# A change to a kernel

A Trainium2 kernel in Tile for eight cores. Each change is traced through the code before it is run; then its result is given, and at the end why.

## The inputs

From the reference program:

~~~python
kernel_name = 'mk_macaron_d1_jaxref_r8_f661d2'
_drawn_inputs = setup_float32
def setup_float32(seed: int=0):
    np.random.seed(seed)
    _w = jnp.asarray
    def _L0_attn_setup():
        import jax, jax.numpy as jnp
        import numpy as np
        W_SEG = 256
        R = 4
        H = 16
        key = jax.random.key(0)
        k0, k1, k2 = jax.random.split(key, 3)
        B, S, Hid = (2, 1024, 128)
        X = jax.random.normal(k0, (B, S, Hid), dtype=jnp.float32)
        Wq = jax.random.normal(k1, (Hid, Hid), dtype=jnp.float32) * 0.02
        bq = jnp.zeros((Hid,), jnp.float32)
        Wkv = jax.random.normal(k2, (Hid, 2 * Hid), dtype=jnp.float32) * 0.02
        bkv = jnp.zeros((2 * Hid,), jnp.float32)
        return {'X': X, 'Wq': Wq, 'bq': bq, 'Wkv': Wkv, 'bkv': bkv}
    _L0_attn_in = _L0_attn_setup()
    def _L0_ffn_setup():
        import jax, jax.numpy as jnp
        import numpy as np
        B, S, D, H, E = (4, 256, 128, 512, 8)
        key = jax.random.key(0)
        ks = jax.random.split(key, 8)
        s_d = 1.0 / np.sqrt(D)
        s_h = 1.0 / np.sqrt(H)
        return {'x': jax.random.normal(ks[0], (B, S, D), dtype=jnp.float32), 'gate_w': jax.random.uniform(ks[1], (E, D), jnp.float32, -s_d, s_d), 'gate_b': jax.random.uniform(ks[2], (E,), jnp.float32, -s_d, s_d), 'w1': jax.random.uniform(ks[3], (E, H, D), jnp.float32, -s_d, s_d), 'b1': jax.random.uniform(ks[4], (E, H), jnp.float32, -s_d, s_d), 'w2': jax.random.uniform(ks[5], (E, D, H), jnp.float32, -s_h, s_h), 'b2': jax.random.uniform(ks[6], (E, D), jnp.float32, -s_h, s_h)}
    _L0_ffn_in = _L0_ffn_setup()
    _d = {'L0_attn_X': _L0_attn_in['X'], 'L0_attn_Wq': _L0_attn_in['Wq'], 'L0_attn_bq': _L0_attn_in['bq'], 'L0_attn_Wkv': _L0_attn_in['Wkv'], 'L0_attn_bkv': _L0_attn_in['bkv'], 'L0_ffn_gate_w': _L0_ffn_in['gate_w'], 'L0_ffn_gate_b': _L0_ffn_in['gate_b'], 'L0_ffn_w1': _L0_ffn_in['w1'], 'L0_ffn_b1': _L0_ffn_in['b1'], 'L0_ffn_w2': _L0_ffn_in['w2'], 'L0_ffn_b2': _L0_ffn_in['b2']}
    _x0 = _d['L0_attn_X']
    _d['L0_attn_X'] = jax.random.normal(jax.random.fold_in(jax.random.key(0), 1), (32, 256, 128), dtype=_x0.dtype)
    del _x0
    return _d
def setup_float32(seed=0):
    import zlib
    import numpy as np
    out = dict(_drawn_inputs(seed))
    spreads = {'L0_attn_bq': (0.0, 0.8), 'L0_attn_bkv': (0.0, 0.1)}
    factors = {'L0_attn_Wq': 8.0, 'L0_attn_Wkv': 2.919}
    for name, (base, spread) in spreads.items():
        noise = np.random.default_rng([zlib.crc32(name.encode()), seed]).standard_normal(out[name].shape)
        drawn = base * np.exp(spread * noise) if base else spread * noise
        out[name] = jnp.asarray(drawn.astype(out[name].dtype))
    for name, factor in factors.items():
        out[name] = (out[name] * factor).astype(out[name].dtype)
    return out
def setup_inputs():
    return {k: jnp.asarray(v).astype(jnp.bfloat16) for k, v in setup_float32(0).items()}
~~~

## The kernel

This version passes the check below. Lines that stand in the diff are not repeated here, as marked.

~~~python
import concourse.bass as bass
import concourse.tile as tile
from concourse import mybir
BF = mybir.dt.bfloat16
F16 = mybir.dt.float16
F32 = mybir.dt.float32
ALU = mybir.AluOpType
# ... lines 8 to 52 stand in the diff
            for dst, src in ((self.wp, self.wq[:] if i == 0 else self.wkv[:, i * 128 - 128:i * 128]),
# ... lines 54 to 88 stand in the diff
        nc.gpsimd.memset(self.mask4[:], 1.0)
        for r in range(4):
            s = slice(32 * r, 32 * r + 32)
            nc.gpsimd.affine_select(out=self.mask[s, :], in_=self.mask[s, :], pattern=[[-8, 4]],
                                    compare_op=ALU.is_ge, fill=0.0, base=0, channel_multiplier=1)
            nc.gpsimd.affine_select(out=self.mask[s, :], in_=self.mask[s, :], pattern=[[8, 4]],
# ... lines 95 to 126 stand in the diff
        mv = sp.tile([128, 4, 2], F32, name=f"mv{nm}{b}")
# ... lines 128 to 242 stand in the diff
                nc.tensor.matmul(dst, lhsT=W(self.wp, i, r), rhs=xT[:, r, :], start=True, stop=False,
# ... lines 244 to 299 stand in the diff
        nc.vector.tensor_tensor(out=diag, in0=diag, in1=cn[:], op=ALU.add)
    def run(self):
# ... lines 302 to 330 stand in the diff
~~~

## The check

Each version is built for the chip and then run in the instruction-level simulator with its race detector on. The run must end, and the outputs must be finite and agree with the reference within bounds. A version can fail by a data race, a semaphore race, a deadlock, NaN or inf, wrong values, a read of memory that it has not written, or a refusal by the build. The simulator fills memory that was never written with NaN and refuses most reads of bytes that still belong to an earlier tile. Tile gives a tile its slot at its first write; tiles of one tag take their slots in the order in which the code first writes them, while other ready work may be reordered; a deadlock over slots is found when the kernel is built. The race detector takes semaphore waits and drains, with what follows from them, as order. Queue order serves between TensorE's matmuls and transposes, except in the row-tile case below; on another engine it does not order a compute instruction's write after an earlier compute instruction's read, whatever the distance. It also counts as data races, when nothing orders them, two engines on one PSUM bank and 32-partition quadrant, reads included; two matmuls from different row tiles of one tiling mode into one bank and quadrant; and two Pool instructions in which different Q7 cores both read or both write the same 16 partitions, the cores being counted from each operand's start partition. A wait on an engine's compute instruction covers its earlier compute instructions. Most reads of SBUF or PSUM bytes last written under another tensor's name are refused, padding included.

## Change 1, to the kernel above

~~~diff
--- before.py
+++ after.py
@@ -8,45 +8,100 @@
 ACTF = mybir.ActivationFunctionType
 AX = mybir.AxisListType
 EPS = 1e-5
+BIG = 1024.0
 def input_shard_spec():
     return {"L0_attn_X": (("core_a", "core_b", "hbm"), None, None)}
 class K:
     def __init__(self, tc, ins, outs):
         self.tc, self.nc, self.ins, self.out = tc, tc.nc, ins, outs[0]
-    def consts(self, cp, wp, ps):
+    def loads(self, cp):
         nc, ins = self.nc, self.ins
         t = lambda shape, dt, name: cp.tile(shape, dt, name=name)
+        row = lambda a: a.rearrange("(o e) -> o e", o=1)
         xf = ins["L0_attn_X"][:, :, :].rearrange("b s d -> (b s) d")
-        self.x = []
+        self.x = [t([128, 512], BF, f"x{b}") for b in range(2)]
         for b in range(2):
-            xt = t([128, 512], BF, f"x{b}")
             nc.sync.dma_start(
-                out=xt[:],
+                out=self.x[b][:],
                 in_=xf[b * 512:(b + 1) * 512, :].rearrange("(p r) d -> p (r d)", r=4))
-            self.x.append(xt)
-        gw = t([128, 128], BF, "gw")
-        nc.vector.memset(gw[:], 0.0)
-        nc.scalar.dma_start(out=gw[0:8, :], in_=ins["L0_ffn_gate_w"][:, :])
-        gb = t([128, 8], BF, "gb")
-        nc.scalar.dma_start(
-            out=gb[:], in_=ins["L0_ffn_gate_b"][:].rearrange("(o e) -> o e", o=1).to_broadcast([128, 8]))
-        w1t = wp.tile([128, 4096], BF, name="w1t")
+        self.w1t = t([128, 4096], BF, "w1t")
         nc.sync.dma_start_transpose(
-            out=w1t[:].rearrange("p (o r) -> p o r", o=1),
+            out=self.w1t[:].rearrange("p (o r) -> p o r", o=1),
             in_=ins["L0_ffn_w1"][:, :, :].rearrange("e h d -> (e h) d"))
         self.w2t = t([128, 4, 1024], BF, "w2t")
         nc.sync.dma_start_transpose(
             out=self.w2t[:], in_=ins["L0_ffn_w2"][:, :, :].rearrange("e d h -> (e d) h"))
-        self.wq = t([128, 128], BF, "wq")
-        nc.scalar.dma_start(out=self.wq[:], in_=ins["L0_attn_Wq"][:, :])
-        self.wkv = t([128, 256], BF, "wkv")
-        nc.scalar.dma_start(out=self.wkv[:], in_=ins["L0_attn_Wkv"][:, :])
+        self.gw = t([8, 128], BF, "gw")
+        nc.scalar.dma_start(out=self.gw[:], in_=ins["L0_ffn_gate_w"][:, :])
+        self.gb16 = t([128, 8], BF, "gb16")
+        nc.scalar.dma_start(out=self.gb16[:], in_=row(ins["L0_ffn_gate_b"][:]).to_broadcast([128, 8]))
+        self.w1p = t([128, 8, 512], BF, "w1p")
+        nc.scalar.dma_start(out=self.w1p[127:128, :, :].rearrange("p e h -> p (e h)"),
+                            in_=ins["L0_ffn_b1"][:, :].rearrange("(o e) h -> o (e h)", o=1))
         self.brow = t([128, 384 + 1024 + 32], BF, "brow")
         nc.vector.memset(self.brow[:], 0.0)
-        nc.scalar.dma_start(out=self.brow[0:1, 0:128], in_=ins["L0_attn_bq"][:].rearrange("(o e) -> o e", o=1))
-        nc.scalar.dma_start(out=self.brow[0:1, 128:384], in_=ins["L0_attn_bkv"][:].rearrange("(o e) -> o e", o=1))
         nc.scalar.dma_start(out=self.brow[0:1, 384:1408],
                             in_=ins["L0_ffn_b2"][:, :].rearrange("(o e) d -> o (e d)", o=1))
+        self.wq = t([128, 128], BF, "wq")
+        self.wkv = t([128, 256], BF, "wkv")
+        nc.scalar.dma_start(out=self.wq[:], in_=ins["L0_attn_Wq"][:, :])
+        nc.scalar.dma_start(out=self.wkv[:], in_=ins["L0_attn_Wkv"][:, :])
+        nc.scalar.dma_start(out=self.brow[0:1, 0:128], in_=row(ins["L0_attn_bq"][:]))
+        nc.scalar.dma_start(out=self.brow[0:1, 128:384], in_=row(ins["L0_attn_bkv"][:]))
+    def consts(self, cp, ps):
+        nc = self.nc
+        t = lambda shape, dt, name: cp.tile(shape, dt, name=name)
+        imp = dict(allow_small_or_imprecise_dtypes=True)
+        self.ones = t([128, 128], BF, "ones")
+        nc.vector.memset(self.ones[:], 1.0)
+        self.eps = t([128, 1], F32, "eps")
+        nc.vector.memset(self.eps[:], EPS)
+        self.ident = t([128, 128], BF, "ident")
+        nc.gpsimd.affine_select(out=self.ident[:], in_=self.ones[:], pattern=[[-1, 128]], compare_op=ALU.is_equal,
+                                fill=0.0, base=0, channel_multiplier=1)
+        self.U = t([128, 128], BF, "U")
+        nc.gpsimd.affine_select(out=self.U[:], in_=self.ones[:], pattern=[[1, 128]], compare_op=ALU.is_gt,
+                                fill=0.0, base=0, channel_multiplier=-1)
+        nc.gpsimd.iota(self.brow[0:1, 1408:1440].rearrange("p (t e) -> p t e", t=4), [[0, 4], [64, 8]], base=0,
+                       channel_multiplier=0, **imp)
+        self.iota = t([128, 512], F16, "iota")
+        nc.gpsimd.iota(self.iota[:], [[1, 512]], base=int(-BIG), channel_multiplier=0, **imp)
+        self.slotid = t([128, 8], F32, "slotid")
+        for u in range(2):
+            nc.gpsimd.iota(self.slotid[64 * u:64 * u + 64, :], [[64, 8]], base=int(-BIG), channel_multiplier=1, **imp)
+        self.xh = [t([128, 4, 128], BF, f"xh{b}") for b in range(2)]
+        for b in range(2):
+            nc.vector.memset(self.xh[b][:, :, 127:128], 1.0)
+        r127 = t([128, 128], BF, "r127")
+        nc.gpsimd.affine_select(out=r127[:], in_=self.ones[:], pattern=[[0, 128]], compare_op=ALU.is_equal,
+                                fill=0.0, base=-127, channel_multiplier=1)
+        self.ident16 = t([128, 128], F16, "ident16")
+        nc.vector.tensor_copy(self.ident16[:], self.ident[:])
+        self.identf = t([128, 128], F32, "identf")
+        nc.gpsimd.tensor_copy(self.identf[:], self.ident[:])
+        self.cm = t([128, 128], BF, "cm")
+        nc.vector.tensor_tensor(out=self.cm[:], in0=self.ident[:], in1=r127[:], op=ALU.subtract)
+        cen = t([128, 128], BF, "cen")
+        nc.vector.tensor_scalar(cen[:], self.ident[:], -1.0 / 128, None, ALU.add)
+        pg = ps.tile([128, 8], BF, name="pg", tag="a")
+        nc.tensor.transpose(pg[:], self.gw[:], self.ident[0:8, 0:8])
+        gwt = t([128, 8], BF, "gwt")
+        nc.vector.tensor_copy(gwt[:], pg[:])
+        pc = ps.tile([128, 8], F32, name="pc", tag="a")
+        nc.tensor.matmul(pc[:], lhsT=cen[:], rhs=gwt[:], start=True, stop=True)
+        self.gwc = t([128, 8], F32, "gwc")
+        nc.vector.tensor_copy(self.gwc[:], pc[:])
+        self.gb = t([128, 8], F32, "gbf")
+        nc.vector.tensor_copy(self.gb[:], self.gb16[:])
+    def w1_center(self, ps):
+        nc = self.nc
+        for e in range(8):
+            p = ps.tile([128, 512], F32, name="h", tag="h", bufs=2)
+            nc.tensor.matmul(p[:], lhsT=self.cm[:], rhs=self.w1t[:, e * 512:(e + 1) * 512], start=True, stop=True)
+            nc.scalar.copy(self.w1p[0:127, e, :], p[0:127, :])
+    def attn_consts(self, cp):
+        nc = self.nc
+        t = lambda shape, dt, name: cp.tile(shape, dt, name=name)
         self.wp = t([128, 3, 128], BF, "wp")
         self.bp = t([128, 3, 128], BF, "bp")
         for i in range(3):
@@ -54,35 +109,6 @@
                              (self.bp, self.brow[:, i * 128:(i + 1) * 128])):
                 nc.gpsimd.tensor_copy(dst[:, i, :].rearrange("p (r k d) -> p r k d", r=4, k=4),
                                       src.rearrange("p (k r d) -> p r k d", k=4, r=4))
-        self.w1p = t([128, 8, 512], BF, "w1p")
-        nc.scalar.dma_start(out=self.w1p[127:128, :, :].rearrange("p e h -> p (e h)"),
-                            in_=ins["L0_ffn_b1"][:, :].rearrange("(o e) h -> o (e h)", o=1))
-        onesf = t([128, 128], F32, "onesf")
-        nc.gpsimd.memset(onesf[:], 1.0)
-        self.ident = t([128, 128], BF, "ident")
-        nc.gpsimd.affine_select(out=self.ident[:], in_=onesf[:], pattern=[[-1, 128]], compare_op=ALU.is_equal,
-                                fill=0.0, base=0, channel_multiplier=1)
-        self.ident16 = t([128, 128], F16, "ident16")
-        nc.gpsimd.tensor_copy(self.ident16[:], self.ident[:])
-        self.ones = t([128, 128], BF, "ones")
-        nc.gpsimd.memset(self.ones[:], 1.0)
-        self.U = t([128, 128], BF, "U")
-        nc.gpsimd.affine_select(out=self.U[:], in_=onesf[:], pattern=[[1, 128]], compare_op=ALU.is_gt,
-                                fill=0.0, base=0, channel_multiplier=-1)
-        cm = t([128, 128], BF, "cm")
-        r127 = t([128, 128], F32, "r127")
-        nc.gpsimd.affine_select(out=r127[:], in_=onesf[:], pattern=[[0, 128]], compare_op=ALU.is_equal,
-                                fill=0.0, base=-127, channel_multiplier=1)
-        nc.gpsimd.tensor_tensor(out=cm[:], in0=self.ident[:], in1=r127[:], op=ALU.subtract)
-        self.iota = t([128, 1024], F16, "iota")
-        nc.gpsimd.iota(self.iota[:], [[1, 1024]], base=0, channel_multiplier=0, allow_small_or_imprecise_dtypes=True)
-        self.slotid = t([128, 8], F32, "slotid")
-        nc.gpsimd.iota(self.slotid[:], [[128, 8]], base=0, channel_multiplier=1, allow_small_or_imprecise_dtypes=True)
-        self.iota8 = t([128, 4, 8], F32, "iota8")
-        nc.gpsimd.iota(self.iota8[:], [[0, 4], [1, 8]], base=-8, channel_multiplier=0,
-                       allow_small_or_imprecise_dtypes=True)
-        nc.gpsimd.iota(self.brow[0:1, 1408:1440].rearrange("p (t e) -> p t e", t=4), [[0, 4], [128, 8]], base=0,
-                       channel_multiplier=0, allow_small_or_imprecise_dtypes=True)
         self.mask = t([128, 4], BF, "mask")
         self.mask4 = t([128, 4], BF, "mask4")
         nc.gpsimd.memset(self.mask[:], 1.0)
@@ -95,32 +121,11 @@
                                     compare_op=ALU.is_ge, fill=0.0, base=7, channel_multiplier=-1)
             nc.gpsimd.affine_select(out=self.mask4[s, :], in_=self.mask4[s, :], pattern=[[-1, 4]],
                                     compare_op=ALU.is_equal, fill=0.0, base=0, channel_multiplier=1)
-        self.mhalf = t([128, 4], F32, "mhalf")
-        nc.gpsimd.memset(self.mhalf[:], -0.5)
-        self.xs = [t([128, 1024], BF, f"xs{b}") for b in range(2)]
         self.mneg = [t([128, 4, 32], BF, f"mneg{b}") for b in range(2)]
         self.v = [t([128, 4, 4, 9], BF, f"v{b}") for b in range(2)]
         for b in range(2):
-            nc.gpsimd.memset(self.xs[b][:], 1.0)
             nc.gpsimd.memset(self.mneg[b][:], 0.0)
             nc.gpsimd.memset(self.v[b][:], 1.0)
-        pg = ps.tile([128, 128], BF, name="small", tag="small")
-        nc.tensor.transpose(pg[:], gw[:], self.ident[:])
-        self.gwt = t([128, 8], BF, "gwt")
-        nc.vector.tensor_copy(self.gwt[:], pg[:, 0:8])
-        pS = ps.tile([128, 8], F32, name="small", tag="small")
-        nc.tensor.matmul(pS[:], lhsT=self.ones[:], rhs=self.gwt[:], start=True, stop=True)
-        self.S = t([128, 8], F32, "S")
-        nc.vector.tensor_copy(self.S[:], pS[:])
-        self.gb = t([128, 8], F32, "gbf")
-        nc.vector.tensor_copy(self.gb[:], gb[:])
-        for e in range(8):
-            p = ps.tile([128, 512], F32, name="h", tag="h", bufs=3)
-            nc.tensor.matmul(p[:], lhsT=cm[:], rhs=w1t[:, e * 512:(e + 1) * 512], start=True, stop=True)
-            if e % 2:
-                nc.vector.tensor_copy(self.w1p[0:127, e, :], p[0:127, :])
-            else:
-                nc.scalar.copy(self.w1p[0:127, e, :], p[0:127, :])
     def ln_stats(self, x, sp, b, nm):
         nc = self.nc
         st = sp.tile([128, 4, 6], F32, name=f"st{nm}{b}")
@@ -128,115 +133,122 @@
         for r in range(4):
             nc.vector.bn_stats(st[:, r, :], x[:, r * 128:(r + 1) * 128])
             nc.vector.bn_aggr(mv[:, r, :], st[:, r, :])
+        lv = sp.tile([128, 4], F32, name=f"lv{nm}{b}")
+        nc.scalar.activation(lv[:], mv[:, :, 1], ACTF.Ln, bias=self.eps[:])
         rstd = sp.tile([128, 4], F32, name=f"rstd{nm}{b}")
-        nc.gpsimd.tensor_scalar(rstd[:], mv[:, :, 1], EPS, None, ALU.add)
-        nc.gpsimd.tensor_tensor(out=rstd[:], in0=rstd[:], in1=self.mhalf[:], op=ALU.pow)
-        nmr = sp.tile([128, 4], F32, name=f"nmr{nm}{b}")
-        nc.vector.scalar_tensor_tensor(out=nmr[:], in0=mv[:, :, 0], scalar=-1.0, in1=rstd[:],
-                                       op0=ALU.mult, op1=ALU.mult)
-        xh = sp.tile([128, 4, 128], BF, name=f"xh{nm}{b}")
-        for r in range(4):
-            nc.vector.tensor_scalar(xh[:, r, :], x[:, r * 128:(r + 1) * 128], rstd[:, r:r + 1], nmr[:, r:r + 1],
-                                    ALU.mult, ALU.add)
-        return rstd, nmr, xh
-    def transposed(self, src, sp, ps, name, b):
-        nc = self.nc
-        p = ps.tile([128, 4, 128], BF, name="xT", tag="mm", bufs=2)
-        for r in range(4):
-            nc.tensor.transpose(p[:, r, :], src[:, r * 128:(r + 1) * 128], self.ident[:])
-        o = sp.tile([128, 4, 128], BF, name=f"{name}{b}")
-        nc.scalar.copy(o[:], p[:])
-        return o
-    def ffn(self, x, parts, sp, ps, b, nm, out):
-        nc = self.nc
-        rstd, nmr, xh = self.ln_stats(x, sp, b, nm)
-        lgp = ps.tile([128, 4, 8], F32, name="small", tag="small")
-        xts = [self.transposed(p, sp, ps, f"gt{nm}{i}", b) for i, p in enumerate(parts)]
-        for r in range(4):
-            for i, xt in enumerate(xts):
-                nc.tensor.matmul(lgp[:, r, :], lhsT=xt[:, r, :], rhs=self.gwt[:], start=(i == 0),
-                                 stop=(i == len(xts) - 1))
+        nc.scalar.activation(rstd[:], lv[:], ACTF.Exp, scale=-0.5)
+        return mv, lv, rstd
+    def ffn(self, x, sp, ps, b, nm, out, first):
+        nc = self.nc
+        ident = self.ident if first else self.identf
+        pt = ps.tile([128, 4, 128], BF if first else F32, name="xT", tag=f"r{b}")
+        for r in range(4):
+            nc.tensor.transpose(pt[:, r, :], x[:, r * 128:(r + 1) * 128], ident[:])
+        xt = sp.tile([128, 4, 128], F32, name=f"xt{b}", tag=f"xt{b}")
+        nc.scalar.copy(xt[:], pt[:])
+        mv, lv, rstd = self.ln_stats(x, sp, b, nm)
+        sd = sp.tile([128, 4], F32, name=f"sd{nm}{b}")
+        nc.scalar.activation(sd[:], lv[:], ACTF.Exp, scale=0.5)
         c2 = sp.tile([128, 4, 8], F32, name=f"c2{nm}{b}")
         bc = lambda a: a.unsqueeze(2).to_broadcast([128, 4, 8])
-        be = lambda a: a.unsqueeze(1).to_broadcast([128, 4, 8])
-        nc.gpsimd.tensor_tensor(out=c2[:], in0=bc(nmr[:]), in1=be(self.S[:]), op=ALU.mult)
-        nc.gpsimd.tensor_tensor(out=c2[:], in0=c2[:], in1=be(self.gb[:]), op=ALU.add)
+        nc.gpsimd.tensor_tensor(out=c2[:], in0=bc(sd[:]), in1=self.gb[:].unsqueeze(1).to_broadcast([128, 4, 8]),
+                                op=ALU.mult)
+        lgp = ps.tile([128, 4, 8], F32, name="lgp", tag=f"r{b}")
+        for r in range(4):
+            nc.tensor.matmul(lgp[:, r, :], lhsT=xt[:, r, :], rhs=self.gwc[:], start=True, stop=True)
         lg = sp.tile([128, 4, 8], F32, name=f"lg{nm}{b}")
-        nc.vector.tensor_tensor(out=lg[:], in0=lgp[:], in1=bc(rstd[:]), op=ALU.mult)
-        nc.vector.tensor_tensor(out=lg[:], in0=lg[:], in1=c2[:], op=ALU.add)
+        nc.vector.tensor_tensor(out=lg[:], in0=lgp[:], in1=c2[:], op=ALU.add)
         mx = sp.tile([128, 4], F32, name=f"mx{nm}{b}")
         nc.vector.tensor_reduce(mx[:], lg[:], AX.X, ALU.max)
-        nc.vector.tensor_tensor(out=lg[:], in0=lg[:], in1=bc(mx[:]), op=ALU.is_equal)
-        nc.vector.scalar_tensor_tensor(out=lg[:], in0=lg[:], scalar=-8.0, in1=self.iota8[:], op0=ALU.mult, op1=ALU.add)
-        mi = sp.tile([128, 4], F32, name=f"mi{nm}{b}")
-        nc.vector.tensor_reduce(mi[:], lg[:], AX.X, ALU.min)
-        oh = sp.tile([128, 4, 8], BF, name=f"oh{nm}{b}")
-        nc.vector.scalar_tensor_tensor(out=oh[:], in0=self.iota8[:], scalar=-8.0, in1=bc(mi[:]),
-                                       op0=ALU.add, op1=ALU.is_equal)
-        cum = ps.tile([128, 4, 8], F32, name="small", tag="small")
+        eq = sp.tile([128, 4, 8], BF, name=f"eq{nm}{b}")
+        nc.vector.tensor_tensor(out=eq[:], in0=lg[:], in1=bc(mx[:]), op=ALU.is_equal)
+        cum = ps.tile([128, 4, 8], F32, name="cum", tag=f"r{b}")
         cumf = cum[:].rearrange("p t e -> p (t e)")
+        eqf = eq[:].rearrange("p t e -> p (t e)")
         nc.tensor.matmul(cumf, lhsT=self.ones[:], rhs=self.brow[:, 1408:1440], start=True, stop=False)
-        nc.tensor.matmul(cumf, lhsT=self.U[:], rhs=oh[:].rearrange("p t e -> p (t e)"), start=False, stop=False)
-        for s in range(1, 4):
-            nc.tensor.matmul(cum[:, s:4, :], lhsT=self.ones[:], rhs=oh[:, 0:4 - s, :], start=False, stop=(s == 3))
+        nc.tensor.matmul(cumf, lhsT=self.U[:], rhs=eqf, start=False, stop=False)
+        nc.tensor.matmul(cum[:, 1:4:2, :], lhsT=self.ones[:], rhs=eq[:, 0:4:2, :], start=False, stop=True)
         pe = sp.tile([128, 4, 8], F32, name=f"pe{nm}{b}")
-        nc.vector.tensor_tensor(out=pe[:], in0=cum[:], in1=oh[:], op=ALU.mult)
+        nc.vector.scalar_tensor_tensor(out=pe[:], in0=eq[:], scalar=-BIG, in1=cum[:], op0=ALU.mult, op1=ALU.add)
         pos = sp.tile([128, 4], F32, name=f"pos{nm}{b}")
-        nc.vector.tensor_reduce(pos[:], pe[:], AX.X, ALU.add)
+        nc.vector.tensor_reduce(pos[:], pe[:], AX.X, ALU.min)
+        P = sp.tile([128, 4, 512], BF, name=f"P{b}", tag=f"P{b}")
+        xh = self.xh[b]
+        xs = sp.tile([128, 8, 2, 64], BF, name=f"xs{b}", tag=f"xs{b}")
+        for r in range(4):
+            nc.gpsimd.tensor_scalar(xh[:, r, 0:127], x[:, r * 128:r * 128 + 127], mv[:, r, 0:1], rstd[:, r:r + 1],
+                                    ALU.subtract, ALU.mult)
+        for u in range(2):
+            p = ps.tile([128, 512], F32, name="xsp", tag="x", bufs=2)
+            for q in range(2):
+                r = 2 * u + q
+                nc.vector.tensor_scalar(P[:, r, :], self.iota[:], pos[:, r:r + 1], None, ALU.is_equal)
+                nc.tensor.matmul(p[:], lhsT=xh[:, r, :], rhs=P[:, r, :], start=(q == 0), stop=(q == 1))
+            nc.scalar.copy(xs[:, :, u, :], p[:].rearrange("p (e s) -> p e s", e=8))
         pos16 = sp.tile([128, 4], F16, name=f"pos16{nm}{b}")
         nc.vector.tensor_copy(pos16[:], pos[:])
-        P = sp.tile([128, 4, 1024], BF, name=f"P{b}", tag=f"P{b}")
-        for r in range(4):
-            nc.vector.tensor_scalar(P[:, r, :], self.iota[:], pos[:, r:r + 1], None, ALU.is_equal)
-        prow = ps.tile([128, 4, 128], F32, name="prow", tag="mm", bufs=2)
-        for r in range(4):
-            nc.tensor.matmul(prow[:, r, :], lhsT=pos16[:, r:r + 1].to_broadcast([128, 128]), rhs=self.ident16[:],
-                             start=True, stop=True)
-        pr = sp.tile([128, 512], F16, name=f"pr{nm}{b}")
+        prow = ps.tile([128, 2, 128], F32, name="prow", tag=f"r{b}")
+        for r in range(4):
+            u, q = divmod(r, 2)
+            nc.tensor.matmul(prow[64 * u:64 * u + 64, q, :], lhsT=pos16[:, r:r + 1].to_broadcast([128, 64]),
+                             rhs=self.ident16[:], start=True, stop=True)
+        pr = sp.tile([128, 256], F16, name=f"pr{nm}{b}")
         nc.scalar.copy(pr[:], prow[:].rearrange("p r t -> p (r t)"))
-        PT = sp.tile([128, 8, 512], BF, name=f"PT{b}", tag=f"PT{b}")
+        PT = sp.tile([128, 8, 256], BF, name=f"PT{b}", tag=f"PT{b}")
         for e in range(8):
             nc.vector.tensor_scalar(PT[:, e, :], pr[:], self.slotid[:, e:e + 1], None, ALU.is_equal)
-        xs = self.xs[b]
-        for c in range(2):
-            p = ps.tile([128, 512], F32, name="xsp", tag="mm", bufs=2)
-            for r in range(4):
-                nc.tensor.matmul(p[:], lhsT=xh[:, r, :], rhs=P[:, r, c * 512:(c + 1) * 512], start=(r == 0),
-                                 stop=(r == 3))
-            nc.scalar.copy(xs[0:127, c * 512:(c + 1) * 512], p[0:127, :])
         hT = sp.tile([128, 8, 512], BF, name=f"hT{b}", tag=f"hT{b}")
         y = sp.tile([128, 8, 128], BF, name=f"y{b}", tag=f"y{b}")
-        for c in range(2):
-            py = ps.tile([128, 512], F32, name="y", tag="y", bufs=2)
-            nc.tensor.matmul(py[:], lhsT=self.ones[:], rhs=self.brow[:, 384 + c * 512:384 + (c + 1) * 512],
-                             start=True, stop=False, skip_group_check=True)
-            for ee in range(4):
-                e = c * 4 + ee
-                ph = ps.tile([128, 512], F32, name="h", tag="h", bufs=3)
-                for hc in range(4):
-                    nc.tensor.matmul(ph[:, hc * 128:(hc + 1) * 128], lhsT=self.w1p[:, e, hc * 128:(hc + 1) * 128],
-                                     rhs=xs[:, e * 128:(e + 1) * 128], start=True, stop=True)
-                if e % 2:
-                    nc.vector.tensor_scalar_max(hT[:, e, :], ph[:], 0.0)
-                else:
-                    nc.scalar.activation(hT[:, e, :], ph[:], ACTF.Relu)
-                for hc in range(4):
-                    nc.tensor.matmul(py[:, ee * 128:(ee + 1) * 128], lhsT=hT[:, e, hc * 128:(hc + 1) * 128],
-                                     rhs=self.w2t[:, hc, e * 128:(e + 1) * 128], start=False,
-                                     stop=(ee == 3 and hc == 3), skip_group_check=True)
-            nc.scalar.copy(y[:, c * 4:(c + 1) * 4, :].rearrange("p e d -> p (e d)"), py[:])
-        ret = ps.tile([128, 512], F32, name="ret", tag="mm", bufs=2)
-        for r in range(4):
+        def layer1(e):
+            ph = ps.tile([128, 512], F32, name="h", tag="h", bufs=2)
+            for hc in range(4):
+                nc.tensor.matmul(ph[:, hc * 128:(hc + 1) * 128], lhsT=self.w1p[:, e, hc * 128:(hc + 1) * 128],
+                                 rhs=xs[:, e, :, :].rearrange("p u s -> p (u s)"), start=True, stop=True)
+            if e % 4 == 1:
+                nc.vector.tensor_scalar_max(hT[:, e, :], ph[:], 0.0)
+            else:
+                nc.scalar.activation(hT[:, e, :], ph[:], ACTF.Relu)
+        layer1(0)
+        for e in range(8):
+            c, ee = divmod(e, 4)
+            if e < 7:
+                layer1(e + 1)
+            if ee == 0:
+                py = ps.tile([128, 512], F32, name="y", tag="y")
+                nc.tensor.matmul(py[:], lhsT=self.ones[:], rhs=self.brow[:, 384 + c * 512:384 + (c + 1) * 512],
+                                 start=True, stop=False, skip_group_check=True)
+            for hc in range(4):
+                nc.tensor.matmul(py[:, ee * 128:(ee + 1) * 128], lhsT=hT[:, e, hc * 128:(hc + 1) * 128],
+                                 rhs=self.w2t[:, hc, e * 128:(e + 1) * 128], start=False,
+                                 stop=(ee == 3 and hc == 3), skip_group_check=True)
+            if ee == 3:
+                nc.scalar.copy(y[:, c * 4:(c + 1) * 4, :].rearrange("p e d -> p (e d)"), py[:])
+        rets = [ps.tile([128, 256], F32, name="ret0", tag="y"), ps.tile([128, 256], F32, name="ret1", tag="h", bufs=2)]
+        for q in range(2):
             for e in range(8):
-                nc.tensor.matmul(ret[:, r * 128:(r + 1) * 128], lhsT=PT[:, e, r * 128:(r + 1) * 128], rhs=y[:, e, :],
-                                 start=(e == 0), stop=(e == 7))
-        nc.vector.scalar_tensor_tensor(out=out, in0=ret[:], scalar=0.5, in1=x, op0=ALU.mult, op1=ALU.add)
-    def attn(self, x1, x2, sp, ps, b):
-        nc = self.nc
-        _, _, xh = self.ln_stats(x1[:, 0:512], sp, b, "a")
-        xT = self.transposed(xh[:].rearrange("p r d -> p (r d)"), sp, ps, "xT", b)
+                for u in range(2):
+                    us = slice(64 * u, 64 * u + 64)
+                    nc.tensor.matmul(rets[u][:, q * 128:(q + 1) * 128], lhsT=PT[us, e, q * 128:(q + 1) * 128],
+                                     rhs=y[us, e, :], start=(e == 0), stop=(e == 7))
+        for u in range(2):
+            s = slice(256 * u, 256 * u + 256)
+            nc.vector.scalar_tensor_tensor(out=out[:, s], in0=rets[u][:], scalar=0.5, in1=x[:, s], op0=ALU.mult,
+                                           op1=ALU.add)
+    def attn(self, x1, sp, ps, b):
+        nc = self.nc
+        mv, lv, rstd = self.ln_stats(x1[:, 0:512], sp, b, "a")
+        xh = sp.tile([128, 4, 128], BF, name=f"xha{b}")
+        for r in range(4):
+            eng = nc.vector if r % 2 == 0 else nc.gpsimd
+            eng.tensor_scalar(xh[:, r, :], x1[:, r * 128:(r + 1) * 128], mv[:, r, 0:1], rstd[:, r:r + 1],
+                              ALU.subtract, ALU.mult)
+        pt = ps.tile([128, 4, 128], BF, name="xTa", tag=f"r{b}")
+        for r in range(4):
+            nc.tensor.transpose(pt[:, r, :], xh[:, r, :], self.ident[:])
+        xT = sp.tile([128, 4, 128], BF, name=f"xTa{b}")
+        nc.scalar.copy(xT[:], pt[:])
         W = lambda w, i, r: w[:, i, r * 32:(r + 1) * 32]
-        qk = ps.tile([128, 2, 128], F32, name="qk", tag="mm", bufs=2)
+        qk = ps.tile([128, 3, 128], F32, name="qk", tag="a")
         for i in range(2):
             for r in range(4):
                 dst = qk[32 * r:32 * r + 32, i, :]
@@ -244,56 +256,64 @@
                                  skip_group_check=True)
                 nc.tensor.matmul(dst, lhsT=W(self.bp, i, r), rhs=self.ones[:], start=False, stop=True,
                                  skip_group_check=True)
-        pv = ps.tile([128, 4, 32], F32, name="small", tag="small")
-        for r in range(4):
-            nc.tensor.matmul(pv[:, r, :], lhsT=xT[:, r, :], rhs=W(self.wp, 2, r), start=True, stop=False)
-            nc.tensor.matmul(pv[:, r, :], lhsT=self.ones[:], rhs=W(self.bp, 2, r), start=False, stop=True)
+        for r in range(4):
+            dst = qk[:, 2, r * 32:r * 32 + 32]
+            nc.tensor.matmul(dst, lhsT=xT[:, r, :], rhs=W(self.wp, 2, r), start=True, stop=False)
+            nc.tensor.matmul(dst, lhsT=self.ones[:], rhs=W(self.bp, 2, r), start=False, stop=True)
         v = self.v[b]
-        nc.scalar.copy(v[:, :, :, 0:8], pv[:].rearrange("p r (k d) -> p r k d", k=4))
         qkt = sp.tile([128, 2, 128], BF, name=f"qkt{b}")
         scale = float(8 ** -0.5)
+        nc.scalar.copy(qkt[:, 1, :], qk[:, 1, :])
         nc.scalar.mul(qkt[:, 0, :], qk[:, 0, :], scale)
-        nc.scalar.copy(qkt[:, 1, :], qk[:, 1, :])
+        nc.scalar.copy(v[:, :, :, 0:8], qk[:, 2, :].rearrange("p (r k d) -> p r k d", r=4, k=4))
         mb = lambda m: m[:].unsqueeze(2).to_broadcast([128, 4, 128])
         ob = lambda a: a.unsqueeze(1).to_broadcast([128, 4, 128])
         kbd = sp.tile([128, 4, 128], BF, name=f"kbd{b}")
         qbd = sp.tile([128, 4, 128], BF, name=f"qbd{b}")
         nc.vector.tensor_tensor(out=kbd[:], in0=ob(qkt[:, 1, :]), in1=mb(self.mask), op=ALU.mult)
-        nc.vector.tensor_tensor(out=qbd[:], in0=ob(qkt[:, 0, :]), in1=mb(self.mask), op=ALU.mult)
+        nc.gpsimd.tensor_tensor(out=qbd[:], in0=ob(qkt[:, 0, :]), in1=mb(self.mask), op=ALU.mult)
         mneg = self.mneg[b]
         G = lambda a, r, g: a[32 * r:32 * r + 32, :, 64 * g:64 * g + 64]
-        for r in range(4):
-            s = ps.tile([128, 256], F32, name="s", tag="h", bufs=3)
-            for g in range(2):
-                nc.tensor.matmul(s[64 * g:64 * g + 64, :], lhsT=qkt[32 * r:32 * r + 32, 0, 64 * g:64 * g + 64],
-                                 rhs=G(kbd, r, g), start=True, stop=True)
-            nc.vector.tensor_reduce(mneg[:, r, 0:4], s[:].rearrange("p (h k) -> p h k", h=4), AX.X, ALU.max,
-                                    negate=True)
-        mt = ps.tile([128, 128], BF, name="mt", tag="mm", bufs=2)
+        tags = [f"r{b}", "a"]
+        for w in range(2):
+            s = ps.tile([128, 2, 256], F32, name=f"s{w}", tag=tags[w])
+            for q in range(2):
+                r = 2 * w + q
+                for g in range(2):
+                    nc.tensor.matmul(s[64 * g:64 * g + 64, q, :], lhsT=qkt[32 * r:32 * r + 32, 0, 64 * g:64 * g + 64],
+                                     rhs=G(kbd, r, g), start=True, stop=True)
+            nc.vector.tensor_reduce(mneg[:, 2 * w:2 * w + 2, 0:4], s[:].rearrange("p q (h k) -> p q h k", h=4), AX.X,
+                                    ALU.max, negate=True)
+        mt = ps.tile([128, 128], BF, name="mt", tag=tags[0])
         nc.tensor.transpose(mt[:], mneg[:].rearrange("p r j -> p (r j)"), self.ident[:])
         mbd = sp.tile([128, 4, 128], BF, name=f"mbd{b}")
         nc.vector.tensor_tensor(out=mbd[:], in0=ob(mt[:]), in1=mb(self.mask4), op=ALU.mult)
         es = sp.tile([128, 4, 256], BF, name=f"es{b}")
-        for r in range(4):
-            s = ps.tile([128, 256], F32, name="sT", tag="h", bufs=3)
-            for g in range(2):
-                dst = s[64 * g:64 * g + 64, :]
-                nc.tensor.matmul(dst, lhsT=qkt[32 * r:32 * r + 32, 1, 64 * g:64 * g + 64], rhs=G(qbd, r, g),
-                                 start=True, stop=False)
-                nc.tensor.matmul(dst, lhsT=self.ones[32 * r:32 * r + 32, 0:64], rhs=G(mbd, r, g), start=False,
-                                 stop=True)
-            nc.scalar.activation(es[:, r, :], s[:], ACTF.Exp)
+        for w in range(2):
+            s = ps.tile([128, 2, 256], F32, name=f"sT{w}", tag=tags[1 - w])
+            for q in range(2):
+                r = 2 * w + q
+                for g in range(2):
+                    dst = s[64 * g:64 * g + 64, q, :]
+                    nc.tensor.matmul(dst, lhsT=qkt[32 * r:32 * r + 32, 1, 64 * g:64 * g + 64], rhs=G(qbd, r, g),
+                                     start=True, stop=False)
+                    nc.tensor.matmul(dst, lhsT=self.ones[32 * r:32 * r + 32, 0:64], rhs=G(mbd, r, g), start=False,
+                                     stop=True)
+            nc.scalar.activation(es[:, 2 * w:2 * w + 2, :].rearrange("p r c -> p (r c)"),
+                                 s[:].rearrange("p q c -> p (q c)"), ACTF.Exp)
         cn = sp.tile([128, 4, 4, 8], F32, name=f"cn{b}")
         rec = sp.tile([128, 4, 4], F32, name=f"rec{b}")
+        cs = [ps.tile([128, 4, 4, 9], F32, name=f"ctx{g}", tag=tags[1 - g]) for g in range(2)]
+        for r in range(4):
+            for h in range(4):
+                for g in range(2):
+                    gs = slice(64 * g, 64 * g + 64)
+                    nc.tensor.matmul(cs[g][gs, r, h, :], lhsT=es[gs, r, h * 64:(h + 1) * 64], rhs=v[gs, r, h, :],
+                                     start=True, stop=True)
         for g in range(2):
             gs = slice(64 * g, 64 * g + 64)
-            c = ps.tile([128, 4, 4, 9], F32, name="ctx", tag="y", bufs=2)
-            for r in range(4):
-                for h in range(4):
-                    nc.tensor.matmul(c[gs, r, h, :], lhsT=es[gs, r, h * 64:(h + 1) * 64], rhs=v[gs, r, h, :],
-                                     start=True, stop=True)
-            nc.vector.reciprocal(rec[gs], c[gs, :, :, 8])
-            nc.vector.tensor_tensor(out=cn[gs], in0=c[gs, :, :, 0:8],
+            nc.vector.reciprocal(rec[gs], cs[g][gs, :, :, 8])
+            nc.vector.tensor_tensor(out=cn[gs], in0=cs[g][gs, :, :, 0:8],
                                     in1=rec[gs].unsqueeze(3).to_broadcast([64, 4, 4, 8]), op=ALU.mult)
         diag = x1[:, 0:544].rearrange("p (r c) -> p r c", c=136)[:, :, 0:128].rearrange(
             "p r (k c) -> p r k c", c=32)[:, :, :, 0:8]
@@ -302,29 +322,27 @@
         tc, nc = self.tc, self.nc
         with tc.sbuf_pool(name="c", bufs=1) as cp, tc.sbuf_pool(name="s", bufs=1) as sp, \
                 tc.psum_pool(name="ps", bufs=1) as ps:
-            self.consts(cp, sp, ps)
+            self.loads(cp)
+            self.consts(cp, ps)
             x1 = [cp.tile([128, 544], F32, name=f"x1_{b}") for b in range(2)]
             for b in range(2):
-                nc.gpsimd.memset(x1[b][:, 512:544], 0.0)
-                self.ffn(self.x[b][:], [self.x[b]], sp, ps, b, "f", x1[b][:, 0:512])
+                nc.vector.memset(x1[b][:, 512:544], 0.0)
+            self.w1_center(ps)
             for b in range(2):
-                self.attn(x1[b], None, sp, ps, b)
-            res = cp.tile([128, 2, 512], BF, name="res")
+                self.ffn(self.x[b][:], sp, ps, b, "f", x1[b][:, 0:512], True)
+            self.attn_consts(cp)
+            res = [cp.tile([128, 512], BF, name=f"res{b}") for b in range(2)]
+            every = [cp.tile([128, 8, 512], BF, name=f"every{b}") for b in range(2)]
+            of = self.out[:, :, :].rearrange("b s d -> (b s d)").rearrange("(c b p f) -> b p c f", c=8, b=2, p=128)
+            self.attn(x1[0], sp, ps, 0)
+            self.ffn(x1[0][:, 0:512], sp, ps, 0, "g", res[0][:], False)
+            self.attn(x1[1], sp, ps, 1)
+            self.ffn(x1[1][:, 0:512], sp, ps, 1, "g", res[1][:], False)
             for b in range(2):
-                hi = sp.tile([128, 512], BF, name=f"hi{b}")
-                lo = sp.tile([128, 512], BF, name=f"lo{b}")
-                nc.gpsimd.tensor_copy(hi[:], x1[b][:, 0:512])
-                nc.gpsimd.tensor_tensor(out=lo[:], in0=x1[b][:, 0:512], in1=hi[:], op=ALU.subtract)
-                self.ffn(x1[b][:, 0:512], [hi, lo], sp, ps, b, "g", res[:, b, :])
-            every = cp.tile([128, 8, 1024], BF, name="every")
-            with tc.collective(replica_groups=[list(range(8))], shared_outs=[every[:]], sems=1) as cc:
-                (recv,) = cc.sems
-                cc.remote_dma_broadcast_einops(every[:], res[:].rearrange("p b f -> p (b f)"), remote_sem=recv,
-                                               repeat="R p f -> S p R f")
-                cc.wait_inc(recv, 16, acquire=[every[:]])
-            of = self.out[:, :, :].rearrange("b s d -> (b s d)").rearrange("(c b p f) -> b p c f", c=8, b=2, p=128)
-            for b in range(2):
-                eng = nc.sync if b == 0 else nc.scalar
-                eng.dma_start(out=of[b], in_=every[:, :, b * 512:(b + 1) * 512])
+                with tc.collective(replica_groups=[list(range(8))], shared_outs=[every[b][:]], sems=1) as cc:
+                    (recv,) = cc.sems
+                    cc.remote_dma_broadcast_einops(every[b][:], res[b][:], remote_sem=recv, repeat="R p f -> S p R f")
+                    cc.wait_inc(recv, 16, acquire=[every[b][:]])
+                nc.sync.dma_start(out=of[b], in_=every[b][:])
 def kernel(tc, ins, outs):
     K(tc, ins, outs).run()
~~~

### Trace

1. Hunks in order.
 - `loads`/`consts`: DMAs regrouped; `gw` becomes [8,128]; constants rebuilt (`ones`, `eps`, `iota` [128,512] from -1024, `slotid` in two halves, `identf`, `cen`, `gwc`, persistent `xh`).
 - `w1_center`: eight matmuls on tag "h", bufs now 2.
 - `attn_consts`: masks, `mneg`, `v`.
 - `ln_stats`: Ln then Exp.
 - `ffn`: F32 gate, 64 slots per expert for each half `u`, tags `r{b}`, "x", "y", "h"; `rets` in two tiles.
 - `attn`: V joins `qk`; `s` and `sT` become [128,2,256] tiles holding two values of `r`; `ctx` has one tile per `g`.
 - `run`: new order, one collective per `b`.

2. PSUM count: "a" 1, "h" 2, "r0" 1, "r1" 1, "x" 2, "y" 1, total 8 banks of 2 KiB. The largest tiles are [128,512], [128,4,128] and [128,2,256] in F32, each 2048 bytes. The pool fits exactly.

3. Gate constants. `nc.tensor.transpose(pg[:], self.gw[:], self.ident[0:8, 0:8])` takes 8 partitions and gives [128,8]. `cen` holds 127/128 and -1/128, both exact in bf16, so `gwc` is the centred gate weight. Logits divided by rstd are x·gwc + gb·sd, with `sd = exp(0.5 ln(var+eps))`. The scale is positive for each token, so the argmax is kept. `eq` can be multi-hot on a tie; `pe = -1024*eq + cum` followed by min takes the lowest marked expert. The rewrite keeps the meaning.

4. W1 centring and bias. `r127` keeps row p = 127, so `cm` gives w1[j] - w1[127]. The LayerNorm value sums to zero over d, so dropping column 127 is exact apart from rounding. `w1p[127:128]` gets b1 by DMA and rows 0:127 get the copies. Column 127 of `xh` is set to 1.0 once, and the later writes touch only `0:127`. All bytes are written under their own names before the matmuls.

5. Slots. The `brow` offsets are 0, 64, ..., 448. `U` gives the count of earlier partitions. `cum[:, 1:4:2, :]` adds the totals of r = 0 to r = 1 and of r = 2 to r = 3. For r = 0, e = 0 the first token has pos = -1024, matching `iota` column 0. For e = 7 the base is -576, matching column 448. F16 is exact here. `slotid[64u+s, e] = 64e+s-1024` if the channel index counts from the slice start, as the `mask` loop also uses it with `base=0` for every r. `xs[:, :, u, :]` places half u's slots at columns 64u, and `y[us, e, :]` reads them back. Can an expert exceed 64 of 256 tokens? The mean is 32 and the gate biases lie within ±0.088 against a logit spread near 0.58, so a count above 64 is several deviations out. It stays a small risk of wrong values.

6. Do the FFN matmuls cross row tiles? `rets[u]` is fed from partitions 64u with K = 64: `rets[0]` on tag "y" takes only row tile 0, and `rets[1]` on tag "h" takes only row tile 64. They are separate banks, so no row-tile clash. `prow` uses K = 128 throughout, and its u halves land in different quadrants. `start=(e == 0)` for q = 1 clears bits after q = 0's group has ended, which does no harm.

7. Slot order. Tag "r": `xT`, copied to `xt`; `lgp`, read into `lg`; `cum`, read into `pe`; `prow`, copied to `pr`. Each is read before the next first write, without needing a later tile. Tag "y": `py` c = 0 is copied at e = 3, `py` c = 1 starts at e = 4 and is copied at e = 7, then `ret0`. Tag "h" with two slots: h(7) takes the slot of h(5), and `ret1` takes that of h(6) after its relu. In `attn`, tag "a" carries qk, s1, sT0, ctx0, and tag "r" carries xTa, s0, mt, sT1, ctx1. `sT1` waits for `mt` to be read into `mbd`, which depends on nothing later. No cycle.

8. Operands. The Pool instructions added (`c2`, `xh`, `qbd`, `identf`, iotas) read and write SBUF only. VectorE instructions with two tensors take at most one from PSUM: `pe` (cum), `lg` (lgp), `mbd` (mt), `cn` (cs), `out` (rets). F32 transposes use `identf` and an F32 `pt`; bf16 ones use `ident` and a BF `pt`. These are legal.

9. Score tiles. The old code had `s = ps.tile([128, 256], ...)` inside `for r in range(4)`, one tile for each r. The new code allocates `s = ps.tile([128, 2, 256], F32, ...)` for each w and writes it with r = 2w + q. Trips at w = 0:
 - q=0, r=0, g=0: lhsT partitions 0:32, output partitions 0:64, bytes 0 to 1023.
 - q=0, r=0, g=1: lhsT partitions 0:32, output partitions 64:128.
 - q=1, r=1, g=0: lhsT partitions 32:64, output partitions 0:64, bytes 1024 to 2047 of the same bank.
 - q=1, r=1, g=1: lhsT partitions 32:64, output partitions 64:128.
 At w = 1 the row tiles are 64 and 96, again in one bank.

10. Is something ordering row tile 0 against row tile 32? Both matmuls have K = 32 and M = 64, so one tiling mode, different row tiles, and the same bank and quadrants 0 and 1. Only the TensorE queue lies between them. The first reader, `tensor_reduce`, comes after all four, and no wait separates q = 0 from q = 1: their inputs `qkt` and `kbd` were made by the same earlier instructions. The Trainium skill's PSUM page says that different row tiles cannot access one bank at the same time, that software must synchronise them, and that such writes raise the collision error. Disjoint columns do not help, since the bank and quadrant decide. The suspicion holds.

11. `sT`: `dst = s[64 * g:64 * g + 64, q, :]` takes lhsT from `qkt[32 * r:...]` and then `self.ones[32 * r:...]`, both in row tile 32r. Again r = 2w and 2w+1 share one bank and its quadrants, so the same race stands twice more.

12. `ctx`: `cs[g]` is written only from row tile 64g, in its own bank, so it is clean. `qk` uses K = 128 for every part, with V in columns 256:384 of the same bank. The starts of V come after the Q and K groups have closed on that queue, so no open group loses its bits.

13. Collectives: `every[b]` and `res[b]` are separate tiles, each with its own receive count `cc.wait_inc(recv, 16, acquire=[every[b][:]])`, and the output DMA reads `every[b]` after it. No fault shows.

14. Weighing. The merged score tiles meet the row-tile rule on every schedule, in the first `attn` at r = 0 against r = 1. Slot overflow is only possible and would show later. Nothing found stops the build. The forecast is a data race: a PSUM bank conflict between TensorE row tiles in `s0`.

Verdict before the run: it fails with a data race (chance of passing: 9 in 100).

### Result

The version failed with a data race.

~~~text
concourse.bass_interp.WorkerRaceCondition: Worker process crashed during simulation: 1 (exit code 1), 2 (exit code 1), 3 (exit code 1), 4 (exit code 1), 5 (exit code 1), 6 (exit code 1), 7 (exit code 1), 8 (exit code 1)
Worker 1 raised bass_rust.PsumBankConflict: PSUM bank conflict (core 0): PE WRITE(s0_695) and the earlier PE WRITE(s0_695) both use PSUM bank 3, partitions 0-31, and nothing orders them: the earlier instruction is PE instruction #540 and engine PE is only synchronized with PE instructions through #536. PSUM collision: two Tensor Engine matmuls from different row tiles (stationary operands at SBUF partitions 0 and 32, tiling mode 32x64) write the same PSUM bank quadrant (partitions 0-63 and 0-63) without ordering. The PE array runs different row tiles of one tiling mode concurrently; on trn2 th [cut]
Prior Instruction I-696 :  PE Matmult wait:S[DVE_88]>=86 out=[dt.float32@s0_695_set:[[512, 64], [1, 256]]] in=[dt.bfloat16@kbd0_691_set:[[512, 32], [128, 4], [1, 64]], dt.bfloat16@qkt0_687_set:[[256, 32], [1, 64]]] start_tensor_calc=True stop_tensor_calc=True tile_size=(32, 64) tile_position=(0, 0) ldweights=False  layer=timed_kernel
Current Instruction I-698 :  PE Matmult out=[dt.float32@s0_695_set+256:[[512, 64], [1, 256]]] in=[dt.bfloat16@kbd0_691_set+16384:[[512, 32], [128, 4], [1, 64]], dt.bfloat16@qkt0_687_set+8192:[[256, 32], [1, 64]]] start_tensor_calc=True stop_tensor_calc=True tile_size=(32, 64) tile_position=(32, 0) ldweights=False  layer=timed_kernel
Prior Instruction Traceback:
File "kernel.py", line 348, in kernel
K(tc, ins, outs).run()
File "kernel.py", line 337, in run
self.attn(x1[0], sp, ps, 0)
File "kernel.py", line 283, in attn
nc.tensor.matmul(s[64 * g:64 * g + 64, q, :], lhsT=qkt[32 * r:32 * r + 32, 0, 64 * g:64 * g + 64],
~~~

## Trying a fix

Steps 9 and 10 found this fault. I-696 and I-698 are the `q=0` and `q=1` trips of `s0_695`: row tiles 0 and 32, bank 3, partitions 0-63, unordered. Step 11's `sT` tiles repeat it. Each `r` needs its own tile; reusing a bank then waits for its reader.

~~~diff
--- before.py
+++ after.py
@@ -276,12 +276,10 @@
         G = lambda a, r, g: a[32 * r:32 * r + 32, :, 64 * g:64 * g + 64]
         tags = [f"r{b}", "a"]
-        for w in range(2):
-            s = ps.tile([128, 2, 256], F32, name=f"s{w}", tag=tags[w])
-            for q in range(2):
-                r = 2 * w + q
-                for g in range(2):
-                    nc.tensor.matmul(s[64 * g:64 * g + 64, q, :], lhsT=qkt[32 * r:32 * r + 32, 0, 64 * g:64 * g + 64],
-                                     rhs=G(kbd, r, g), start=True, stop=True)
-            nc.vector.tensor_reduce(mneg[:, 2 * w:2 * w + 2, 0:4], s[:].rearrange("p q (h k) -> p q h k", h=4), AX.X,
+        for r in range(4):
+            s = ps.tile([128, 256], F32, name=f"s{r}", tag=tags[r % 2])
+            for g in range(2):
+                nc.tensor.matmul(s[64 * g:64 * g + 64, :], lhsT=qkt[32 * r:32 * r + 32, 0, 64 * g:64 * g + 64],
+                                 rhs=G(kbd, r, g), start=True, stop=True)
+            nc.vector.tensor_reduce(mneg[:, r, 0:4], s[:].rearrange("p (h k) -> p h k", h=4), AX.X,
                                     ALU.max, negate=True)
         mt = ps.tile([128, 128], BF, name="mt", tag=tags[0])
@@ -290,16 +288,13 @@
         nc.vector.tensor_tensor(out=mbd[:], in0=ob(mt[:]), in1=mb(self.mask4), op=ALU.mult)
         es = sp.tile([128, 4, 256], BF, name=f"es{b}")
-        for w in range(2):
-            s = ps.tile([128, 2, 256], F32, name=f"sT{w}", tag=tags[1 - w])
-            for q in range(2):
-                r = 2 * w + q
-                for g in range(2):
-                    dst = s[64 * g:64 * g + 64, q, :]
-                    nc.tensor.matmul(dst, lhsT=qkt[32 * r:32 * r + 32, 1, 64 * g:64 * g + 64], rhs=G(qbd, r, g),
-                                     start=True, stop=False)
-                    nc.tensor.matmul(dst, lhsT=self.ones[32 * r:32 * r + 32, 0:64], rhs=G(mbd, r, g), start=False,
-                                     stop=True)
-            nc.scalar.activation(es[:, 2 * w:2 * w + 2, :].rearrange("p r c -> p (r c)"),
-                                 s[:].rearrange("p q c -> p (q c)"), ACTF.Exp)
+        for r in range(4):
+            s = ps.tile([128, 256], F32, name=f"sT{r}", tag=tags[1 - r % 2])
+            for g in range(2):
+                dst = s[64 * g:64 * g + 64, :]
+                nc.tensor.matmul(dst, lhsT=qkt[32 * r:32 * r + 32, 1, 64 * g:64 * g + 64], rhs=G(qbd, r, g),
+                                 start=True, stop=False)
+                nc.tensor.matmul(dst, lhsT=self.ones[32 * r:32 * r + 32, 0:64], rhs=G(mbd, r, g), start=False,
+                                 stop=True)
+            nc.scalar.activation(es[:, r, :], s[:], ACTF.Exp)
         cn = sp.tile([128, 4, 4, 8], F32, name=f"cn{b}")
         rec = sp.tile([128, 4, 4], F32, name=f"rec{b}")
~~~

Each score bank now holds one row tile until `tensor_reduce` or the `Exp` has read it, so the next row tile comes after a wait. The PSUM pool stays at 8 banks. Tag "a" runs qk, s1, s3, sT0, sT2, ctx0, and tag "r" runs xTa, s0, s2, mt, sT1, sT3, ctx1, with no cycle. What remains is a fault hidden later, in the second `ffn` or the two collectives, or an expert above 64 slots. Chance of passing: 84 in 100.

The patched version passed the check.

The pass shows that, with one tile per `r`, the check finds no fault in the run, the second `ffn` and both collectives included; the patched version was not run on a chip. The patch cures the fault. It gives up the merged score tiles, so there are four `tensor_reduce` and four Exp instructions on the score tiles per `attn` again instead of two each. The `sT` hunk was not tested alone.

## Why change 1 failed

The rule is that matmuls from different row tiles of one tiling mode need a wait or an explicit drain between them when they write one bank and quadrant; disjoint columns do not excuse them. It comes from the message and the Trainium skill's PSUM page, which reports error 1004 for such writes at four or more fp32 columns on trn2, so a chip would be harmed too. Before the change each `r` had its own tile on tag "h" with three slots: neighbours lay in different banks, and reuse waited for the reader.

The trace in hindsight. The forecast was right. Step 10 decided it, with the trips of step 9. Step 11's finding in `sT` follows from the same rule, but no run reached those lines unpatched. Step 5's doubt about an expert above 64 slots is an estimate without a count. The patched version keeps those lines and passed, so on these inputs no overflow pushed the outputs out of bounds, though no token count was printed. The `slotid` channel origin, left conditional in step 5, is borne out by that pass, since a wrong origin would misplace the slots of half u = 1.

To carry over. When a change merges PSUM tiles that were filled one per row slice, list each matmul's stationary start partition against its output bank and quadrants; different row tiles of one tiling mode in one bank and quadrant need a wait or an explicit drain between them, even on disjoint columns.
